# Output stage reworked: bias folded into the residual on GpSimd, ReLU and add fused on VectorE, and the last column block finished in two halves

A Trainium2 kernel in raw Bass, reviewed for correctness before it was run.

## The reference

~~~python
import numpy as np
import jax
import jax.numpy as jnp
def _softmax(x, axis=-1):
    return jax.nn.softmax(x, axis=axis)
def _gelu(x):
    return jax.nn.gelu(x, approximate=True)
def _silu(x):
    return jax.nn.silu(x)
def _sigmoid(x):
    return jax.nn.sigmoid(x)
def _layernorm(x, axis=-1, eps=1e-05):
    m = jnp.mean(x, axis=axis, keepdims=True)
    v = jnp.var(x, axis=axis, keepdims=True)
    return (x - m) / jnp.sqrt(v + eps)
def _scatter_add(tgt, idx, src, axis=0):
    return tgt.at[idx].add(src)
def _segment_sum(src, seg, n):
    return jax.ops.segment_sum(src, seg, n)
kernel_name = 'mk_adj_preln_d1_adj_r2_4ea8b2'
def setup_inputs(seed: int=0):
    np.random.seed(seed)
    _w = jnp.asarray
    def _rec_inputs():
        import jax
        import jax.numpy as jnp
        _gk = jax.random.key(seed)
        x = -0.0002928 + 1 * jax.random.normal(jax.random.fold_in(_gk, 1), (8192, 128), jnp.float32)
        _w = (1.0 + jnp.arange(8192, dtype=jnp.float32)) ** (-0.5)
        _w = _w / _w.mean()
        _pij = jnp.clip(0.000488281 * _w[:, None] * _w[None, :], 0.0, 1.0)
        _a = jax.random.uniform(jax.random.fold_in(_gk, 2), (8192, 8192)) < _pij
        _a = jnp.logical_or(_a, jnp.eye(8192, dtype=bool))
        _af = _a.astype(jnp.float32)
        _af = _af * jax.random.uniform(jax.random.fold_in(_gk, 3), (8192, 8192), jnp.float32, 0.05, 1)
        adj = _af
        return (x, adj)
    x, adj = _rec_inputs()
    def _L0_gnn_setup():
        import jax, jax.numpy as jnp
        import numpy as np
        N, D_IN, D_OUT = (8192, 128, 128)
        key = jax.random.key(seed)
        k1, k2, k3, k4 = jax.random.split(key, 4)
        x = jax.random.normal(k1, (N, D_IN), dtype=jnp.float32)
        adj = jax.random.uniform(k2, (N, N), dtype=jnp.float32)
        W = jax.random.normal(k3, (D_IN, D_OUT), dtype=jnp.float32) / np.sqrt(D_IN)
        b = jax.random.normal(k4, (D_OUT,), dtype=jnp.float32) * 0.01
        return {'x': x, 'adj': adj, 'W': W, 'b': b}
    _L0_gnn_all = _L0_gnn_setup()
    _L0_gnn_in = {k: v for k, v in _L0_gnn_all.items() if k in ('W', 'b')}
    del _L0_gnn_all
    return {'x': x, 'adj': adj, 'L0_gnn_W': _L0_gnn_in['W'], 'L0_gnn_b': _L0_gnn_in['b']}
def reference(x, adj, L0_gnn_W, L0_gnn_b):
    import jax
    import jax.numpy as jnp
    def _L0_gnn_ref(x, adj, W, b):
        import jax, jax.numpy as jnp
        import numpy as np
        N, D_IN, D_OUT = (8192, 128, 128)
        support = jnp.matmul(x, W)
        out = jnp.matmul(adj, support) + b
        return jax.nn.relu(out)
    h = jnp.maximum(_layernorm(x, axis=-1), 0.0)
    x = x + _L0_gnn_ref(h, adj, L0_gnn_W, L0_gnn_b)
    return x
_drawn_inputs = setup_inputs
def setup_inputs(seed=0):
    import zlib
    import numpy as np
    out = dict(_drawn_inputs(seed))
    spreads = {}
    factors = {'L0_gnn_b': 8.0}
    for name, (base, spread) in spreads.items():
        noise = np.random.default_rng([zlib.crc32(name.encode()), seed]).standard_normal(out[name].shape)
        drawn = base * np.exp(spread * noise) if base else spread * noise
        out[name] = jnp.asarray(drawn.astype(out[name].dtype))
    for name, factor in factors.items():
        out[name] = (out[name] * factor).astype(out[name].dtype)
    return out
~~~

## The kernel before

This version passed the check below.

~~~python
from contextlib import ExitStack
import concourse.bass as bass
from concourse import mybir
P = 128
BANK = 512
N = 8192
TILES = N // P
COL_BLOCKS = N // BANK
PSUM_BANKS = 8
WIDTHS = [6, 2, 6, 2]
DEPTHS = [1, 3, 1, 3]
FIRST_BLOCK = [0, 6, 8, 14]
FIRST_BANK = [0, 6, 0, 6]
STEPS = [-(-TILES // d) for d in DEPTHS]
FIRST_STEP = [sum(STEPS[:g]) for g in range(len(WIDTHS))]
ALL_STEPS = sum(STEPS)
LAST = ALL_STEPS - 1
RAW_SLOTS, HIGH_SLOTS, LOW_SLOTS = 4, 3, 2
WIDEST = max(w * d for w, d in zip(WIDTHS, DEPTHS)) * BANK
OPENING = [1, 1, 2, 2]
BATCHES = [(0, 1), (1, 4)] + [(t, t + 4) for t in range(4, TILES, 4)]
X_SLOTS = 4
Z_SLOTS = 2
DRAIN_AT = [3, 6, 8, 11, 13, 16]
PROJECT_AFTER, RELU_AFTER, STORE_AFTER = 1, 4, 9
OUT_SLOTS = 2
EPS = 1e-5
ALU = mybir.AluOpType
ACT = mybir.ActivationFunctionType
AXIS = mybir.AxisListType
F32 = mybir.dt.float32
F32R = mybir.dt.float32r
def group_of(t):
    return max(g for g in range(len(WIDTHS)) if FIRST_STEP[g] <= t)
def depth_of(t):
    g = group_of(t)
    return min(DEPTHS[g], TILES - (t - FIRST_STEP[g]) * DEPTHS[g])
def x_slot(j):
    return max(j - 1, 0) % X_SLOTS
def drained_at(t, after):
    for g in range(len(WIDTHS) - 1):
        for c in range(WIDTHS[g]):
            if FIRST_STEP[g + 1] + DRAIN_AT[c] + after == t:
                return FIRST_BLOCK[g] + c
    return None
def bank_of(n):
    g = max(g for g in range(len(WIDTHS)) if FIRST_BLOCK[g] <= n)
    return FIRST_BANK[g] + n - FIRST_BLOCK[g]
def gnn_layer(nc, x_rows, x_blocks, adj_groups, W, b, out_blocks):
    with ExitStack() as ctx:
        def sb(name, shape, dt=F32):
            return ctx.enter_context(nc.sbuf_tensor(name, shape, dt))
        def sem(name):
            return ctx.enter_context(nc.semaphore(name))
        raw = sb("raw", [P, RAW_SLOTS, WIDEST])
        high = sb("high", [P, HIGH_SLOTS, WIDEST], F32R)
        low = sb("low", [P, LOW_SLOTS, WIDEST], F32R)
        h_high = sb("h_high", [P, TILES, P], F32R)
        h_low = sb("h_low", [P, TILES, P], F32R)
        x_sb = sb("x_sb", [P, X_SLOTS, BANK])
        z_sb = sb("z_sb", [P, Z_SLOTS, BANK])
        squares = sb("squares", [P, 4, P])
        neg_sum = sb("neg_sum", [P, TILES])
        neg_mean = sb("neg_mean", [P, TILES])
        sum_squares = sb("sum_squares", [P, TILES])
        var_eps = sb("var_eps", [P, TILES])
        minus_half = sb("minus_half", [P, TILES])
        rstd = sb("rstd", [P, TILES])
        W_sb = sb("W_sb", [P, P])
        W_high = sb("W_high", [P, P], F32R)
        W_low = sb("W_low", [P, P], F32R)
        bias = sb("bias", [P, 1])
        sum_high = sb("sum_high", [P, OUT_SLOTS, BANK], F32R)
        sum_low = sb("sum_low", [P, OUT_SLOTS, BANK], F32R)
        relu_out = sb("relu_out", [P, OUT_SLOTS, BANK])
        banks = ctx.enter_context(nc.psum_tensor("banks", [P, PSUM_BANKS, BANK], F32))
        raw_landed = [sem(f"raw_landed{s}") for s in range(RAW_SLOTS)]
        opening_landed = [sem(f"opening_landed{i}") for i in range(len(OPENING))]
        closing_landed = [sem(f"closing_landed{c}") for c in range(WIDTHS[-1])]
        x_landed = [sem(f"x_landed{s}") for s in range(X_SLOTS)]
        x_first_landed = sem("x_first_landed")
        res_landed = [sem(f"res_landed{s}") for s in range(X_SLOTS)]
        params_landed = sem("params_landed")
        constants_ready = sem("constants_ready")
        summed = sem("summed")
        mean_ready = sem("mean_ready")
        squared = sem("squared")
        var_ready = sem("var_ready")
        rstd_ready = sem("rstd_ready")
        z_ready = sem("z_ready")
        h_high_ready = sem("h_high_ready")
        h_low_ready = sem("h_low_ready")
        W_high_ready = sem("W_high_ready")
        W_low_ready = sem("W_low_ready")
        opening_high = sem("opening_high")
        opening_low = sem("opening_low")
        closing_high = sem("closing_high")
        closing_low = sem("closing_low")
        high_ready = sem("high_ready")
        low_ready = sem("low_ready")
        high_used = sem("high_used")
        products_done = sem("products_done")
        closing_products = sem("closing_products")
        sum_high_ready = sem("sum_high_ready")
        sum_low_ready = sem("sum_low_ready")
        projected = sem("projected")
        relu_ready = sem("relu_ready")
        output_ready = sem("output_ready")
        stored = [sem(f"stored{s}") for s in range(X_SLOTS)]
        block = ctx.enter_context(nc.Block())
        def columns(t):
            g = group_of(t)
            return WIDTHS[g] * depth_of(t) * BANK
        def landed(t):
            return 16 * len([s for s in range(1, t + 1) if s % RAW_SLOTS == t % RAW_SLOTS])
        def x_landed_count(j):
            return 16 * len([i for i in range(1, j + 1) if x_slot(i) == x_slot(j)])
        @block.sync
        def _(sp):
            def load_x(j):
                if j > X_SLOTS:
                    sp.wait_ge(z_ready, BATCHES[j - X_SLOTS][1])
                first, end = BATCHES[j]
                at = first % 4
                into = x_sb[:, x_slot(j), at * P:(at + end - first) * P]
                sp.dma_start(into, x_rows[:, first * P:end * P]) \
                  .then_inc(x_first_landed if j == 0 else x_landed[x_slot(j)], 16)
            def load_residual(n):
                if n < X_SLOTS:
                    sp.wait_ge(z_ready, TILES)
                else:
                    sp.wait_ge(stored[n % X_SLOTS], 16 * (n // X_SLOTS))
                sp.dma_start(x_sb[:, n % X_SLOTS, :], x_blocks[n]).then_inc(res_landed[n % X_SLOTS], 16)
            def store(n):
                sp.wait_ge(output_ready, n + 1)
                sp.dma_start(out_blocks[n], x_sb[:, n % X_SLOTS, :]).then_inc(stored[n % X_SLOTS], 16)
            load_x(0)
            start = 0
            for i, width in enumerate(OPENING):
                cols = slice(start * BANK, (start + width) * BANK)
                sp.dma_start(raw[:, 0, cols], adj_groups[0][0][:, cols]).then_inc(opening_landed[i], 16)
                start += width
                if i == 0:
                    load_x(1)
                if i == 1:
                    load_x(2)
                if i == 2:
                    load_x(3)
            sp.dma_start(W_sb[:, :], W).then_inc(params_landed, 16)
            sp.dma_start(bias[:, :], b).then_inc(params_landed, 16)
            for t in range(1, ALL_STEPS):
                g = group_of(t)
                s = t - FIRST_STEP[g]
                if g == 0 and s % 4 == 1 and s // 4 + 4 < len(BATCHES):
                    load_x(s // 4 + 4)
                if t >= RAW_SLOTS:
                    sp.wait_ge(low_ready, t - RAW_SLOTS + 1)
                if t == LAST:
                    half = columns(t) // WIDTHS[g]
                    for c in range(WIDTHS[g]):
                        cols = slice(c * half, (c + 1) * half)
                        sp.dma_start(raw[:, t % RAW_SLOTS, cols], adj_groups[g][s][:, cols]) \
                          .then_inc(closing_landed[c], 16)
                else:
                    sp.dma_start(raw[:, t % RAW_SLOTS, 0:columns(t)], adj_groups[g][s]) \
                      .then_inc(raw_landed[t % RAW_SLOTS], 16)
                n = drained_at(t, 0)
                if n is not None:
                    load_residual(n)
                n = drained_at(t, STORE_AFTER)
                if n is not None:
                    store(n)
            for t in range(ALL_STEPS, ALL_STEPS + STORE_AFTER):
                n = drained_at(t, STORE_AFTER)
                if n is not None:
                    store(n)
            for n in range(FIRST_BLOCK[-1], COL_BLOCKS):
                load_residual(n)
            for n in range(FIRST_BLOCK[-1], COL_BLOCKS):
                store(n)
            for s in range(X_SLOTS):
                sp.wait_ge(stored[s], 16 * (COL_BLOCKS // X_SLOTS))
        @block.gpsimd
        def _(pool):
            nc.gpsimd.memset(minus_half[:, :], -0.5).then_inc(constants_ready, 1)
            pool.wait_ge(constants_ready, 1)
            for j, (first, end) in enumerate(BATCHES):
                pool.wait_ge(var_ready, j + 1)
                nc.gpsimd.tensor_tensor(rstd[:, first:end], var_eps[:, first:end],
                                        minus_half[:, first:end], ALU.pow).then_inc(rstd_ready, 1)
                pool.wait_ge(rstd_ready, j + 1)
                if j >= 3:
                    pool.wait_ge(h_low_ready, BATCHES[j - Z_SLOTS][1])
                for t in range(first, end):
                    cols = slice(t % 4 * P, t % 4 * P + P)
                    nc.gpsimd.tensor_scalar(z_sb[:, x_slot(j) % Z_SLOTS, cols],
                                            x_sb[:, x_slot(j), cols],
                                            neg_mean[:, t:t + 1], rstd[:, t:t + 1],
                                            ALU.add, ALU.mult).then_inc(z_ready, 1)
        @block.scalar
        def _(act):
            def square(j, tiles):
                act.wait_ge(mean_ready, j + 1)
                for t in tiles:
                    cols = slice(t % 4 * P, t % 4 * P + P)
                    if t >= 4:
                        act.wait_ge(squared, t - 3)
                    nc.scalar.activation(squares[:, t % 4, :], x_sb[:, x_slot(j), cols], ACT.Square,
                                         bias=neg_mean[:, t:t + 1],
                                         accum_out=sum_squares[:, t:t + 1]).then_inc(squared, 1)
            def rectify(j):
                first, end = BATCHES[j]
                act.wait_ge(z_ready, end)
                at = first % 4
                nc.scalar.activation(h_high[:, first:end, :],
                                     z_sb[:, x_slot(j) % Z_SLOTS, at * P:(at + end - first) * P]
                                     .rearrange("p (t d) -> p t d", d=P),
                                     ACT.Relu).then_inc(h_high_ready, 1)
            def opening(i):
                start = sum(OPENING[:i])
                cols = slice(start * BANK, (start + OPENING[i]) * BANK)
                act.wait_ge(opening_landed[i], 16)
                nc.scalar.activation(high[:, 0, cols], raw[:, 0, cols], ACT.Copy).then_inc(opening_high, 1)
            def sum_to_high(n):
                if n >= OUT_SLOTS:
                    act.wait_ge(projected, n - OUT_SLOTS + 1)
                nc.scalar.activation(sum_high[:, n % OUT_SLOTS, :], banks[:, bank_of(n), :],
                                     ACT.Copy).then_inc(sum_high_ready, 1)
            def relu(n):
                act.wait_ge(projected, n + 1)
                if n >= OUT_SLOTS:
                    act.wait_ge(output_ready, n - OUT_SLOTS + 1)
                nc.scalar.activation(relu_out[:, n % OUT_SLOTS, :], banks[:, bank_of(n), :], ACT.Relu,
                                     bias=bias[:, 0:1]).then_inc(relu_ready, 1)
            square(0, range(0, 1))
            opening(0)
            rectify(0)
            opening(1)
            square(1, range(1, 4))
            opening(2)
            rectify(1)
            opening(3)
            act.wait_ge(params_landed, 32)
            nc.scalar.activation(W_high[:, :], W_sb[:, :], ACT.Copy).then_inc(W_high_ready, 1)
            square(2, range(4, 8))
            for t in range(1, ALL_STEPS):
                g = group_of(t)
                s = t - FIRST_STEP[g]
                if t >= HIGH_SLOTS:
                    act.wait_ge(low_ready, t - HIGH_SLOTS + 1)
                    act.wait_ge(high_used, t - HIGH_SLOTS + 1)
                if t == LAST:
                    half = columns(t) // WIDTHS[g]
                    for c in range(WIDTHS[g]):
                        cols = slice(c * half, (c + 1) * half)
                        act.wait_ge(closing_landed[c], 16)
                        nc.scalar.activation(high[:, t % HIGH_SLOTS, cols], raw[:, t % RAW_SLOTS, cols],
                                             ACT.Copy).then_inc(closing_high, 1)
                else:
                    act.wait_ge(raw_landed[t % RAW_SLOTS], landed(t))
                    nc.scalar.activation(high[:, t % HIGH_SLOTS, 0:columns(t)],
                                         raw[:, t % RAW_SLOTS, 0:columns(t)],
                                         ACT.Copy).then_inc(high_ready, 1)
                if g == 0:
                    j = t // 4 + 3
                    if t % 4 == 1 and j < len(BATCHES):
                        square(j, range(BATCHES[j][0], BATCHES[j][0] + 2))
                    if t % 4 == 2:
                        if j < len(BATCHES):
                            square(j, range(BATCHES[j][0] + 2, BATCHES[j][1]))
                        if j - 1 < len(BATCHES):
                            rectify(j - 1)
                n = drained_at(t, 0)
                if n is not None:
                    act.wait_ge(products_done, FIRST_STEP[group_of(t)])
                    sum_to_high(n)
                n = drained_at(t, RELU_AFTER)
                if n is not None:
                    relu(n)
            for c in range(WIDTHS[-1]):
                act.wait_ge(closing_products, c + 1)
                sum_to_high(FIRST_BLOCK[-1] + c)
            for c in range(WIDTHS[-1]):
                relu(FIRST_BLOCK[-1] + c)
        @block.vector
        def _(dve):
            def mean(j):
                first, end = BATCHES[j]
                at = first % 4
                if j == 0:
                    dve.wait_ge(x_first_landed, 16)
                else:
                    dve.wait_ge(x_landed[x_slot(j)], x_landed_count(j))
                nc.vector.tensor_reduce(neg_sum[:, first:end],
                                        x_sb[:, x_slot(j), at * P:(at + end - first) * P]
                                        .rearrange("p (t d) -> p t d", d=P),
                                        AXIS.X, ALU.add, negate=True).then_inc(summed, 1)
                dve.wait_ge(summed, j + 1)
                nc.vector.tensor_scalar(neg_mean[:, first:end], neg_sum[:, first:end], 1.0 / P, None,
                                        ALU.mult).then_inc(mean_ready, 1)
            def variance(j):
                first, end = BATCHES[j]
                dve.wait_ge(squared, end)
                nc.vector.tensor_scalar(var_eps[:, first:end], sum_squares[:, first:end], 1.0 / P, EPS,
                                        ALU.mult, ALU.add).then_inc(var_ready, 1)
            def rectified_low(j):
                first, end = BATCHES[j]
                at = first % 4
                dve.wait_ge(h_high_ready, j + 1)
                nc.vector.scalar_tensor_tensor(h_low[:, first:end, :],
                                               z_sb[:, x_slot(j) % Z_SLOTS, at * P:(at + end - first) * P]
                                               .rearrange("p (t d) -> p t d", d=P),
                                               0.0, h_high[:, first:end, :].bitcast(F32),
                                               ALU.max, ALU.subtract).then_inc(h_low_ready, end - first)
            def opening(i):
                start = sum(OPENING[:i])
                cols = slice(start * BANK, (start + OPENING[i]) * BANK)
                dve.wait_ge(opening_high, i + 1)
                last = nc.vector.tensor_tensor(low[:, 0, cols], raw[:, 0, cols],
                                               high[:, 0, cols].bitcast(F32), ALU.subtract)
                last.then_inc(opening_low if i < len(OPENING) - 1 else low_ready, 1)
            def sum_to_low(n):
                dve.wait_ge(sum_high_ready, n + 1)
                nc.vector.tensor_tensor(sum_low[:, n % OUT_SLOTS, :], banks[:, bank_of(n), :],
                                        sum_high[:, n % OUT_SLOTS, :].bitcast(F32),
                                        ALU.subtract).then_inc(sum_low_ready, 1)
            def add_x(n):
                dve.wait_ge(relu_ready, n + 1)
                dve.wait_ge(res_landed[n % X_SLOTS], 16 * (n // X_SLOTS + 1))
                nc.vector.tensor_tensor(x_sb[:, n % X_SLOTS, :], x_sb[:, n % X_SLOTS, :],
                                        relu_out[:, n % OUT_SLOTS, :], ALU.add).then_inc(output_ready, 1)
            mean(0)
            variance(0)
            rectified_low(0)
            opening(0)
            mean(1)
            opening(1)
            variance(1)
            mean(2)
            opening(2)
            rectified_low(1)
            opening(3)
            variance(2)
            mean(3)
            dve.wait_ge(W_high_ready, 1)
            nc.vector.tensor_tensor(W_low[:, :], W_sb[:, :], W_high[:, :].bitcast(F32),
                                    ALU.subtract).then_inc(W_low_ready, 1)
            for t in range(1, ALL_STEPS):
                g = group_of(t)
                if t >= LOW_SLOTS:
                    dve.wait_ge(products_done, t - LOW_SLOTS + 1)
                if t == LAST:
                    half = columns(t) // WIDTHS[g]
                    for c in range(WIDTHS[g]):
                        cols = slice(c * half, (c + 1) * half)
                        dve.wait_ge(closing_high, c + 1)
                        nc.vector.tensor_tensor(low[:, t % LOW_SLOTS, cols], raw[:, t % RAW_SLOTS, cols],
                                                high[:, t % HIGH_SLOTS, cols].bitcast(F32),
                                                ALU.subtract).then_inc(closing_low, 1)
                else:
                    dve.wait_ge(high_ready, t)
                    nc.vector.tensor_tensor(low[:, t % LOW_SLOTS, 0:columns(t)],
                                            raw[:, t % RAW_SLOTS, 0:columns(t)],
                                            high[:, t % HIGH_SLOTS, 0:columns(t)].bitcast(F32),
                                            ALU.subtract).then_inc(low_ready, 1)
                if g == 0:
                    j = t // 4 + 3
                    if t % 4 == 0 and j < len(BATCHES):
                        mean(j)
                    if t % 4 == 2:
                        if j < len(BATCHES):
                            variance(j)
                        if j - 1 < len(BATCHES):
                            rectified_low(j - 1)
                n = drained_at(t, 0)
                if n is not None:
                    sum_to_low(n)
                n = drained_at(t, RELU_AFTER)
                if n is not None:
                    add_x(n)
            for c in range(WIDTHS[-1]):
                sum_to_low(FIRST_BLOCK[-1] + c)
            for c in range(WIDTHS[-1]):
                add_x(FIRST_BLOCK[-1] + c)
        @block.tensor
        def _(pe):
            def product(t, c, k, h, tile, slot, start=False, stop=False):
                g = group_of(t)
                at = (c * depth_of(t) + k) * BANK
                return nc.tensor.matmul(banks[:, FIRST_BANK[g] + c, :],
                                        h[:, (t - FIRST_STEP[g]) * DEPTHS[g] + k, :],
                                        tile[:, slot, at:at + BANK], start=start, stop=stop)
            def h_is_there(t, sem_of, counts_tiles):
                if group_of(t) > 0:
                    return
                j = max(j for j in range(len(BATCHES)) if BATCHES[j][0] <= t)
                if t == BATCHES[j][0]:
                    pe.wait_ge(sem_of, BATCHES[j][1] if counts_tiles else j + 1)
            def project(n):
                slot = n % OUT_SLOTS
                out = banks[:, bank_of(n), :]
                if n == 0:
                    pe.wait_ge(W_low_ready, 1)
                pe.wait_ge(sum_low_ready, n + 1)
                nc.tensor.matmul(out, W_high[:, :], sum_high[:, slot, :], start=True, stop=False)
                nc.tensor.matmul(out, W_low[:, :], sum_high[:, slot, :], start=False, stop=False)
                nc.tensor.matmul(out, W_high[:, :], sum_low[:, slot, :], start=False, stop=True) \
                  .then_inc(projected, 1)
            h_is_there(0, h_high_ready, False)
            for i in range(len(OPENING)):
                pe.wait_ge(opening_high, i + 1)
                if i == 0:
                    pe.wait_ge(h_low_ready, 1)
                for c in range(sum(OPENING[:i]), sum(OPENING[:i + 1])):
                    product(0, c, 0, h_high, high, 0, start=True)
                    last = product(0, c, 0, h_low, high, 0)
            last.then_inc(high_used, 1)
            for i in range(len(OPENING)):
                if i < len(OPENING) - 1:
                    pe.wait_ge(opening_low, i + 1)
                else:
                    pe.wait_ge(low_ready, 1)
                for c in range(sum(OPENING[:i]), sum(OPENING[:i + 1])):
                    last = product(0, c, 0, h_high, low, 0)
            last.then_inc(products_done, 1)
            for t in range(1, LAST):
                g = group_of(t)
                s = t - FIRST_STEP[g]
                order = [(c, k) for k in range(depth_of(t)) for c in range(WIDTHS[g])]
                opens, closes = s == 0, s == STEPS[g] - 1
                pe.wait_ge(high_ready, t)
                h_is_there(t, h_high_ready, False)
                if opens and g >= 2:
                    pe.wait_ge(relu_ready, FIRST_BLOCK[g - 1])
                for c, k in order:
                    product(t, c, k, h_high, high, t % HIGH_SLOTS, start=opens and k == 0)
                h_is_there(t, h_low_ready, True)
                for c, k in order:
                    last = product(t, c, k, h_low, high, t % HIGH_SLOTS)
                last.then_inc(high_used, 1)
                pe.wait_ge(low_ready, t + 1)
                for c, k in order:
                    last = product(t, c, k, h_high, low, t % LOW_SLOTS, stop=closes and k == depth_of(t) - 1)
                last.then_inc(products_done, 1)
                n = drained_at(t, PROJECT_AFTER)
                if n is not None:
                    project(n)
            t = LAST
            g = group_of(t)
            for c in range(WIDTHS[g]):
                pe.wait_ge(closing_high, c + 1)
                for k in range(depth_of(t)):
                    product(t, c, k, h_high, high, t % HIGH_SLOTS)
                    product(t, c, k, h_low, high, t % HIGH_SLOTS)
                pe.wait_ge(closing_low, c + 1)
                for k in range(depth_of(t)):
                    last = product(t, c, k, h_high, low, t % LOW_SLOTS, stop=k == depth_of(t) - 1)
                last.then_inc(closing_products, 1)
            for c in range(WIDTHS[g]):
                project(FIRST_BLOCK[g] + c)
def kernel(x, adj, L0_gnn_W, L0_gnn_b):
    import numpy as np
    import concourse.bacc as bacc
    from concourse.bass_utils import run_bass_kernel_spmd
    nc = bacc.Bacc("TRN2", target_bir_lowering=False, num_devices=1)
    x, adj = np.asarray(x), np.asarray(adj)
    arrays = {
        "x_rows": np.ascontiguousarray(x.reshape(TILES, P, P).transpose(1, 0, 2)).reshape(P, TILES * P),
        "x_blocks": np.ascontiguousarray(x.T.reshape(P, COL_BLOCKS, BANK).transpose(1, 0, 2)),
        "W": np.ascontiguousarray(L0_gnn_W),
        "b": np.ascontiguousarray(L0_gnn_b).reshape(P, 1),
    }
    for g, (first, width, depth) in enumerate(zip(FIRST_BLOCK, WIDTHS, DEPTHS)):
        rows = adj[first * BANK:(first + width) * BANK].reshape(width, BANK, TILES, P)
        for part, k0, k1, deep in (("", 0, TILES // depth * depth, depth), ("_end", TILES // depth * depth, TILES, 1)):
            if k1 > k0:
                tiles = rows[:, :, k0:k1].reshape(width, BANK, (k1 - k0) // deep, deep, P)
                arrays[f"adj{g}{part}"] = np.ascontiguousarray(tiles.transpose(2, 4, 0, 3, 1)) \
                    .reshape((k1 - k0) // deep, P, width * deep * BANK)
    ap = {name: nc.dram_tensor(name, a.shape, F32, kind="ExternalInput").ap() for name, a in arrays.items()}
    out = nc.dram_tensor("out_blocks", (COL_BLOCKS, P, BANK), F32, kind="ExternalOutput").ap()
    adj_groups = [[ap[f"adj{g}{part}"][s] for part in ("", "_end") if f"adj{g}{part}" in arrays
                   for s in range(arrays[f"adj{g}{part}"].shape[0])] for g in range(len(WIDTHS))]
    gnn_layer(nc, ap["x_rows"], ap["x_blocks"], adj_groups, ap["W"], ap["b"], out)
    result = run_bass_kernel_spmd(nc, [arrays], core_ids=[0]).results[0]["out_blocks"]
    return np.ascontiguousarray(result.transpose(0, 2, 1)).reshape(N, P)
~~~

## The change

The ScalarE ReLU pass and its buffer are removed by writing x + relu(s + b) as (x + b) + max(s, -b). GpSimd adds the bias to each residual block, and one VectorE instruction reads the projected PSUM bank, takes the maximum with -b and adds the residual. To shorten the tail, the last block's closing products are issued as two half-bank runs. Its sum is evacuated in pieces by ScalarE and VectorE, projected by plain fp32 matmuls into two idle banks, and stored as two DMAs from two queues.

~~~diff
--- before.py
+++ after.py
@@ -21,11 +21,12 @@
 BATCHES = [(0, 1), (1, 4)] + [(t, t + 4) for t in range(4, TILES, 4)]
 X_SLOTS = 4
 Z_SLOTS = 2
 DRAIN_AT = [3, 6, 8, 11, 13, 16]
-PROJECT_AFTER, RELU_AFTER, STORE_AFTER = 1, 4, 9
+PROJECT_AFTER, FINISH_AFTER, STORE_AFTER = 1, 4, 9
 OUT_SLOTS = 2
 EPS = 1e-5
+HALF = BANK // 2
 ALU = mybir.AluOpType
 ACT = mybir.ActivationFunctionType
 AXIS = mybir.AxisListType
 F32 = mybir.dt.float32
@@ -71,9 +72,10 @@
         W_low = sb("W_low", [P, P], F32R)
         bias = sb("bias", [P, 1])
         sum_high = sb("sum_high", [P, OUT_SLOTS, BANK], F32R)
         sum_low = sb("sum_low", [P, OUT_SLOTS, BANK], F32R)
-        relu_out = sb("relu_out", [P, OUT_SLOTS, BANK])
+        neg_bias = sb("neg_bias", [P, 1])
+        last_sum = sb("last_sum", [P, BANK])
         banks = ctx.enter_context(nc.psum_tensor("banks", [P, PSUM_BANKS, BANK], F32))
         raw_landed = [sem(f"raw_landed{s}") for s in range(RAW_SLOTS)]
         opening_landed = [sem(f"opening_landed{i}") for i in range(len(OPENING))]
         closing_landed = [sem(f"closing_landed{c}") for c in range(WIDTHS[-1])]
@@ -103,9 +105,12 @@
         closing_products = sem("closing_products")
         sum_high_ready = sem("sum_high_ready")
         sum_low_ready = sem("sum_low_ready")
         projected = sem("projected")
-        relu_ready = sem("relu_ready")
+        neg_bias_ready = sem("neg_bias_ready")
+        x_biased = sem("x_biased")
+        last_sum_ready = sem("last_sum_ready")
+        last_projected = sem("last_projected")
         output_ready = sem("output_ready")
         stored = [sem(f"stored{s}") for s in range(X_SLOTS)]
         block = ctx.enter_context(nc.Block())
         def columns(t):
@@ -175,12 +180,15 @@
                 if n is not None:
                     store(n)
             for n in range(FIRST_BLOCK[-1], COL_BLOCKS):
                 load_residual(n)
-            for n in range(FIRST_BLOCK[-1], COL_BLOCKS):
+            for n in range(FIRST_BLOCK[-1], COL_BLOCKS - 1):
                 store(n)
+            n = COL_BLOCKS - 1
+            sp.wait_ge(output_ready, n + 1)
+            sp.dma_start(out_blocks[n][:, 0:HALF], x_sb[:, n % X_SLOTS, 0:HALF]).then_inc(stored[n % X_SLOTS], 16)
             for s in range(X_SLOTS):
-                sp.wait_ge(stored[s], 16 * (COL_BLOCKS // X_SLOTS))
+                sp.wait_ge(stored[s], 16 * (COL_BLOCKS // X_SLOTS + (s == n % X_SLOTS)))
         @block.gpsimd
         def _(pool):
             nc.gpsimd.memset(minus_half[:, :], -0.5).then_inc(constants_ready, 1)
             pool.wait_ge(constants_ready, 1)
@@ -196,8 +204,14 @@
                     nc.gpsimd.tensor_scalar(z_sb[:, x_slot(j) % Z_SLOTS, cols],
                                             x_sb[:, x_slot(j), cols],
                                             neg_mean[:, t:t + 1], rstd[:, t:t + 1],
                                             ALU.add, ALU.mult).then_inc(z_ready, 1)
+            pool.wait_ge(params_landed, 32)
+            nc.gpsimd.tensor_scalar(neg_bias[:, :], bias[:, :], -1.0, None, ALU.mult).then_inc(neg_bias_ready, 1)
+            for n in range(COL_BLOCKS):
+                pool.wait_ge(res_landed[n % X_SLOTS], 16 * (n // X_SLOTS + 1))
+                nc.gpsimd.tensor_scalar(x_sb[:, n % X_SLOTS, :], x_sb[:, n % X_SLOTS, :], bias[:, 0:1], None,
+                                        ALU.add).then_inc(x_biased, 1)
         @block.scalar
         def _(act):
             def square(j, tiles):
                 act.wait_ge(mean_ready, j + 1)
@@ -225,14 +239,8 @@
                 if n >= OUT_SLOTS:
                     act.wait_ge(projected, n - OUT_SLOTS + 1)
                 nc.scalar.activation(sum_high[:, n % OUT_SLOTS, :], banks[:, bank_of(n), :],
                                      ACT.Copy).then_inc(sum_high_ready, 1)
-            def relu(n):
-                act.wait_ge(projected, n + 1)
-                if n >= OUT_SLOTS:
-                    act.wait_ge(output_ready, n - OUT_SLOTS + 1)
-                nc.scalar.activation(relu_out[:, n % OUT_SLOTS, :], banks[:, bank_of(n), :], ACT.Relu,
-                                     bias=bias[:, 0:1]).then_inc(relu_ready, 1)
             square(0, range(0, 1))
             opening(0)
             rectify(0)
             opening(1)
@@ -273,16 +281,20 @@
                 n = drained_at(t, 0)
                 if n is not None:
                     act.wait_ge(products_done, FIRST_STEP[group_of(t)])
                     sum_to_high(n)
-                n = drained_at(t, RELU_AFTER)
-                if n is not None:
-                    relu(n)
-            for c in range(WIDTHS[-1]):
-                act.wait_ge(closing_products, c + 1)
-                sum_to_high(FIRST_BLOCK[-1] + c)
-            for c in range(WIDTHS[-1]):
-                relu(FIRST_BLOCK[-1] + c)
+            n = COL_BLOCKS - 1
+            act.wait_ge(closing_products, 1)
+            sum_to_high(n - 1)
+            act.wait_ge(closing_products, 2)
+            nc.scalar.activation(last_sum[:, 0:HALF], banks[:, bank_of(n), 0:HALF],
+                                 ACT.Copy).then_inc(last_sum_ready, 1)
+            act.wait_ge(closing_products, 3)
+            nc.scalar.activation(last_sum[:, HALF:HALF + P], banks[:, bank_of(n), HALF:HALF + P],
+                                 ACT.Copy).then_inc(last_sum_ready, 1)
+            act.wait_ge(output_ready, n + 2)
+            act.dma_start(out_blocks[n][:, HALF:BANK], x_sb[:, n % X_SLOTS, HALF:BANK]) \
+               .then_inc(stored[n % X_SLOTS], 16)
         @block.vector
         def _(dve):
             def mean(j):
                 first, end = BATCHES[j]
@@ -323,13 +335,21 @@
                 dve.wait_ge(sum_high_ready, n + 1)
                 nc.vector.tensor_tensor(sum_low[:, n % OUT_SLOTS, :], banks[:, bank_of(n), :],
                                         sum_high[:, n % OUT_SLOTS, :].bitcast(F32),
                                         ALU.subtract).then_inc(sum_low_ready, 1)
-            def add_x(n):
-                dve.wait_ge(relu_ready, n + 1)
-                dve.wait_ge(res_landed[n % X_SLOTS], 16 * (n // X_SLOTS + 1))
-                nc.vector.tensor_tensor(x_sb[:, n % X_SLOTS, :], x_sb[:, n % X_SLOTS, :],
-                                        relu_out[:, n % OUT_SLOTS, :], ALU.add).then_inc(output_ready, 1)
+            def finish(n):
+                dve.wait_ge(x_biased, n + 1)
+                dve.wait_ge(projected, n + 1)
+                nc.vector.scalar_tensor_tensor(x_sb[:, n % X_SLOTS, :], banks[:, bank_of(n), :], neg_bias[:, 0:1],
+                                               x_sb[:, n % X_SLOTS, :], ALU.max, ALU.add) \
+                  .then_inc(output_ready, 1)
+            def finish_last(half):
+                n = COL_BLOCKS - 1
+                cols = slice(half * HALF, (half + 1) * HALF)
+                dve.wait_ge(last_projected, half + 1)
+                nc.vector.scalar_tensor_tensor(x_sb[:, n % X_SLOTS, cols], banks[:, half, 0:HALF],
+                                               neg_bias[:, 0:1], x_sb[:, n % X_SLOTS, cols],
+                                               ALU.max, ALU.add).then_inc(output_ready, 1)
             mean(0)
             variance(0)
             rectified_low(0)
             opening(0)
@@ -374,15 +394,22 @@
                             rectified_low(j - 1)
                 n = drained_at(t, 0)
                 if n is not None:
                     sum_to_low(n)
-                n = drained_at(t, RELU_AFTER)
-                if n is not None:
-                    add_x(n)
-            for c in range(WIDTHS[-1]):
-                sum_to_low(FIRST_BLOCK[-1] + c)
-            for c in range(WIDTHS[-1]):
-                add_x(FIRST_BLOCK[-1] + c)
+                n = drained_at(t, FINISH_AFTER)
+                if n is not None:
+                    if n == 0:
+                        dve.wait_ge(neg_bias_ready, 1)
+                    finish(n)
+            n = COL_BLOCKS - 1
+            sum_to_low(n - 1)
+            finish(n - 1)
+            dve.wait_ge(closing_products, 3)
+            nc.vector.tensor_copy(last_sum[:, HALF + P:BANK], banks[:, bank_of(n), HALF + P:BANK]) \
+              .then_inc(last_sum_ready, 1)
+            dve.wait_ge(x_biased, n + 1)
+            finish_last(0)
+            finish_last(1)
         @block.tensor
         def _(pe):
             def product(t, c, k, h, tile, slot, start=False, stop=False):
                 g = group_of(t)
@@ -422,17 +449,17 @@
                     pe.wait_ge(low_ready, 1)
                 for c in range(sum(OPENING[:i]), sum(OPENING[:i + 1])):
                     last = product(0, c, 0, h_high, low, 0)
             last.then_inc(products_done, 1)
-            for t in range(1, LAST):
+            for t in range(1, LAST - 1):
                 g = group_of(t)
                 s = t - FIRST_STEP[g]
                 order = [(c, k) for k in range(depth_of(t)) for c in range(WIDTHS[g])]
                 opens, closes = s == 0, s == STEPS[g] - 1
                 pe.wait_ge(high_ready, t)
                 h_is_there(t, h_high_ready, False)
                 if opens and g >= 2:
-                    pe.wait_ge(relu_ready, FIRST_BLOCK[g - 1])
+                    pe.wait_ge(output_ready, FIRST_BLOCK[g - 1])
                 for c, k in order:
                     product(t, c, k, h_high, high, t % HIGH_SLOTS, start=opens and k == 0)
                 h_is_there(t, h_low_ready, True)
                 for c, k in order:
@@ -444,21 +471,35 @@
                 last.then_inc(products_done, 1)
                 n = drained_at(t, PROJECT_AFTER)
                 if n is not None:
                     project(n)
-            t = LAST
-            g = group_of(t)
-            for c in range(WIDTHS[g]):
-                pe.wait_ge(closing_high, c + 1)
-                for k in range(depth_of(t)):
-                    product(t, c, k, h_high, high, t % HIGH_SLOTS)
-                    product(t, c, k, h_low, high, t % HIGH_SLOTS)
-                pe.wait_ge(closing_low, c + 1)
-                for k in range(depth_of(t)):
-                    last = product(t, c, k, h_high, low, t % LOW_SLOTS, stop=k == depth_of(t) - 1)
+            def close(c, at, end):
+                for t in (LAST - 1, LAST):
+                    pe.wait_ge(closing_high if t == LAST else high_ready, c + 1 if t == LAST else t)
+                    for h in (h_high, h_low):
+                        for k in range(depth_of(t)):
+                            part(t, c, k, h, high, t % HIGH_SLOTS, at, end)
+                    pe.wait_ge(closing_low if t == LAST else low_ready, c + 1 if t == LAST else t + 1)
+                    for k in range(depth_of(t)):
+                        last = part(t, c, k, h_high, low, t % LOW_SLOTS, at, end)
                 last.then_inc(closing_products, 1)
-            for c in range(WIDTHS[g]):
-                project(FIRST_BLOCK[g] + c)
+            def part(t, c, k, h, tile, slot, at, end):
+                col = (c * depth_of(t) + k) * BANK
+                return nc.tensor.matmul(banks[:, FIRST_BANK[-1] + c, at:end],
+                                        h[:, (t - FIRST_STEP[-1]) * DEPTHS[-1] + k, :],
+                                        tile[:, slot, col + at:col + end], start=False,
+                                        stop=at > 0 or (t == LAST and tile is low), skip_group_check=at > 0)
+            def project_last(half):
+                pe.wait_ge(last_sum_ready, 1 + 2 * half)
+                nc.tensor.matmul(banks[:, half, 0:HALF], W_sb[:, :], last_sum[:, half * HALF:(half + 1) * HALF],
+                                 start=True, stop=True).then_inc(last_projected, 1)
+            close(0, 0, BANK)
+            close(1, 0, HALF)
+            project(COL_BLOCKS - 2)
+            close(1, HALF, BANK)
+            pe.wait_ge(output_ready, FIRST_BLOCK[-1])
+            project_last(0)
+            project_last(1)
 def kernel(x, adj, L0_gnn_W, L0_gnn_b):
     import numpy as np
     import concourse.bacc as bacc
     from concourse.bass_utils import run_bass_kernel_spmd
~~~

## The check

The check is the build for the chip, then a run in the instruction-level simulator with its race detector on. The run must end, and the outputs must be finite and agree with the reference within bounds. The ways it can end:

A. it passes
B. a data race: two accesses to the same memory (SBUF, PSUM or DRAM) that nothing orders, a PSUM bank conflict among them
C. a semaphore race: a wait that different increments can meet, or an increment or clear that is not ordered with a wait and can change what the wait sees
D. deadlock or hang: instructions wait on each other for ever, whether the build finds the cycle, the simulator stops, or the run times out
E. NaN or inf turns up in an output or on the way
F. wrong values: finite, but they differ from the reference by more than the check allows
G. a read of memory that was never written or still holds another tile's data, or an access out of bounds
H. the build refuses the kernel: no space, an operand or instruction that the hardware rules do not allow, or a check of the builder such as low-precision accumulation
I. the chip stops the program with an error

## The review, before the run

**Algebra and operands.** `max(s, -b) + (x + b)` equals `x + relu(s + b)`. `scalar_tensor_tensor` takes one PSUM input, one SBUF input and a `[P, 1]` scalar, in the argument order that `rectified_low` already uses. GpSimd touches only SBUF.

**Residual slots: safe.** The chain is load, `res_landed`, GpSimd add, `x_biased`, `finish`, `output_ready`, store, `stored`, next load. Block 15 loads once `stored[3]` reaches 48 (blocks 3, 7, 11). The final wait is 16*(4+1) = 80, which needs both half stores, so their order does not matter.

**Step counts: safe.**
- The PE loop now ends at step 169, so `high_used` and `products_done` both reach 170. ScalarE needs 169 and VectorE needs 170 at step 171.
- Steps 170 and 171 sit in high slots 2 and 0 and low slots 0 and 1, and nothing overwrites them.
- `close` waits for `high_ready` 170 and `low_ready` 171, which are exactly the totals.
- `closing_products` reaches 3, `projected` 15 and `output_ready` 17, matching every wait.

**Bank reuse between groups: safe.** `output_ready` at 6 and 8 covers banks 0-5 and 6-7. `pe.wait_ge(output_ready, FIRST_BLOCK[-1])` frees banks 0 and 1 for `project_last`.

**Deadlock: none found.** `finish(n)` runs four steps after its residual load is issued, `project(n)` runs one step after, and every slot's earlier store precedes the load that needs it. `project(14)` needs only `closing_products` 1 through ScalarE and VectorE.

**Accumulation.** No `start=True` touches bank 7 between the two halves, so the written bits stay set and the second half keeps accumulating. The `stop` and `skip_group_check` arguments look consistent, though the group check is a smaller doubt.

**Bank 7 at the tail: least trusted.** Block 15 lives in bank 7.
- After `close(1, 0, HALF)` raises `closing_products` to 2, ScalarE reads `banks[:, bank_of(n), 0:HALF]`. PE goes on to `project(14)` and then `close(1, HALF, BANK)`, which writes columns 256-511 of the same bank.
- PE's only intervening wait is `sum_low_ready` 15. It follows ScalarE's earlier `sum_to_high(14)`, not this read. No semaphore orders the read against the later writes.
- The columns are disjoint, but the Trainium skill's PSUM page says two engines in one bank and quadrant collide even at disjoint columns, and asks for guards by bank.
- Timing may keep the pair apart: the read is about 0.36 µs, while `project(14)` streams three 512-column matmuls. That is luck rather than ordering.
- After `closing_products` 3, ScalarE reads 256:384 and VectorE reads 384:512 of bank 7, released by the same increment. The same page counts read against read as a collision.
- The previous version had no such pair: `products_done` or `closing_products`, then `sum_high_ready`, `sum_low_ready`, `projected` and `relu_ready` put every access to a bank in a chain.

**`last_sum_ready`: also doubtful.** It is raised twice by ScalarE and once by VectorE, whose `tensor_copy` waits only for `closing_products` 3. Nothing puts ScalarE's first increment before VectorE's. The wait `last_sum_ready, 1 + 2 * half` with half 0 asks for 1, so VectorE's increment could meet it while `last_sum[:, 0:HALF]` is unwritten. The wait for 3 is sound. Every compute semaphore in the old version had one producing engine.

The unordered bank 7 accesses come before that wait in execution, so a detector working by bank would report them first. A detector working by bytes would leave only the semaphore ambiguity, or pass.

**Uninitialised reads and numerics.** `last_sum` is fully covered by 0:256, 256:384 and 384:512. `W_sb` is ordered through `W_low_ready`. A plain fp32 projection loses no accuracy against the split one.

A 0.23, B 0.43, C 0.23, D 0.02, E 0.01, F 0.02, G 0.01, H 0.04, I 0.01

Forecast: B

## The result

The version failed with a data race.

~~~text
PsumBankConflict: PSUM bank conflict (core 0): PE WRITE(banks) and the earlier Activation READ(banks) both use PSUM bank 7, partitions 0-31, and nothing orders them: the earlier instruction is Activation instruction #274 and engine PE is only synchronized with Activation instructions through #273. Two engines may not access one 2048-byte PSUM bank within the same 32-partition quadrant at the same time, reads included and whether or not their bytes overlap (here partitions 0-127 on Activation and 0-127 on PE): the bank is one single-ported RAM per partition and the hardware does not arbitrate. On trn2 the NEFF runs to completion and NRT reports TRAINIUM_NC_ERROR_TYPE_PSUM_COLLISION (NRT_EXEC_COMPLETED_WITH_ERR, code 1004), a colliding read can return corrupted data and a colliding Activation or DVE write is mostly dropped; measured for every pairing of a PE write, an Activation read or write and a DVE read or write in one block, clean across quadrants and across banks. Order the two with a semaphore wait, or put them on different banks. (neuron-cc's scheduler fences such pairs, in a pass concourse does not run; Tile serializes the accesses to each PSUM bank.)
Prior Instruction I-1589 : ACT Activation wait:S[closing_products]>=2 out=[dt.float32@last_sum_set:[[512, 128], [1, 256]]] in=[dt.float32@banks_set+3584:[[4096, 128], [1, 256]], 0, 1, 0] func=ActivationFunctionType.Copy  update:S[last_sum_ready]++1
Current Instruction I-5865 :  PE Matmult wait:S[high_ready]>=170 out=[dt.float32@banks_set+3840:[[4096, 128], [1, 256]]] in=[dt.float32r@high_set+7936:[[9216, 128], [1, 256]], dt.float32r@h_high_set+7680:[[8192, 128], [1, 128]]] start_tensor_calc=False stop_tensor_calc=True tile_size=(128, 128) tile_position=(0, 0) 
~~~

## The repair

A later version passed the same check. Against the failing version:

~~~diff
--- before.py
+++ after.py
@@ -286,11 +286,10 @@
             act.wait_ge(closing_products, 1)
             sum_to_high(n - 1)
             act.wait_ge(closing_products, 2)
-            nc.scalar.activation(last_sum[:, 0:HALF], banks[:, bank_of(n), 0:HALF],
-                                 ACT.Copy).then_inc(last_sum_ready, 1)
-            act.wait_ge(closing_products, 3)
-            nc.scalar.activation(last_sum[:, HALF:HALF + P], banks[:, bank_of(n), HALF:HALF + P],
-                                 ACT.Copy).then_inc(last_sum_ready, 1)
+            for half in range(2):
+                cols = slice(half * HALF, (half + 1) * HALF)
+                nc.scalar.activation(last_sum[:, cols], banks[:, bank_of(n), cols],
+                                     ACT.Copy).then_inc(last_sum_ready, 1)
             act.wait_ge(output_ready, n + 2)
             act.dma_start(out_blocks[n][:, HALF:BANK], x_sb[:, n % X_SLOTS, HALF:BANK]) \
                .then_inc(stored[n % X_SLOTS], 16)
@@ -403,9 +402,6 @@
             n = COL_BLOCKS - 1
             sum_to_low(n - 1)
             finish(n - 1)
-            dve.wait_ge(closing_products, 3)
-            nc.vector.tensor_copy(last_sum[:, HALF + P:BANK], banks[:, bank_of(n), HALF + P:BANK]) \
-              .then_inc(last_sum_ready, 1)
             dve.wait_ge(x_biased, n + 1)
             finish_last(0)
             finish_last(1)
@@ -472,33 +468,22 @@
                 n = drained_at(t, PROJECT_AFTER)
                 if n is not None:
                     project(n)
-            def close(c, at, end):
+            for c in range(WIDTHS[-1]):
                 for t in (LAST - 1, LAST):
                     pe.wait_ge(closing_high if t == LAST else high_ready, c + 1 if t == LAST else t)
                     for h in (h_high, h_low):
                         for k in range(depth_of(t)):
-                            part(t, c, k, h, high, t % HIGH_SLOTS, at, end)
+                            product(t, c, k, h, high, t % HIGH_SLOTS)
                     pe.wait_ge(closing_low if t == LAST else low_ready, c + 1 if t == LAST else t + 1)
                     for k in range(depth_of(t)):
-                        last = part(t, c, k, h_high, low, t % LOW_SLOTS, at, end)
+                        last = product(t, c, k, h_high, low, t % LOW_SLOTS, stop=t == LAST and k == depth_of(t) - 1)
                 last.then_inc(closing_products, 1)
-            def part(t, c, k, h, tile, slot, at, end):
-                col = (c * depth_of(t) + k) * BANK
-                return nc.tensor.matmul(banks[:, FIRST_BANK[-1] + c, at:end],
-                                        h[:, (t - FIRST_STEP[-1]) * DEPTHS[-1] + k, :],
-                                        tile[:, slot, col + at:col + end], start=False,
-                                        stop=at > 0 or (t == LAST and tile is low), skip_group_check=at > 0)
-            def project_last(half):
-                pe.wait_ge(last_sum_ready, 1 + 2 * half)
+            project(COL_BLOCKS - 2)
+            pe.wait_ge(output_ready, FIRST_BLOCK[-1])
+            for half in range(2):
+                pe.wait_ge(last_sum_ready, half + 1)
                 nc.tensor.matmul(banks[:, half, 0:HALF], W_sb[:, :], last_sum[:, half * HALF:(half + 1) * HALF],
                                  start=True, stop=True).then_inc(last_projected, 1)
-            close(0, 0, BANK)
-            close(1, 0, HALF)
-            project(COL_BLOCKS - 2)
-            close(1, HALF, BANK)
-            pe.wait_ge(output_ready, FIRST_BLOCK[-1])
-            project_last(0)
-            project_last(1)
 def kernel(x, adj, L0_gnn_W, L0_gnn_b):
     import numpy as np
     import concourse.bacc as bacc
~~~

## Which parts matter

Each of these was run through the same check:

- only the part of the repair at lines 289 to 293 (from `nc.scalar.activation(last_sum[:, 0:HALF], banks[:, bank_of(n), 0:HALF]`) of the failing version: failed with a data race, as before
- only the part of the repair at lines 406 to 408 (from `dve.wait_ge(closing_products, 3)`) of the failing version: failed with a data race, as before
- only the part of the repair at lines 480 to 501 (from `part(t, c, k, h, high, t % HIGH_SLOTS, at, end)`) of the failing version: deadlocked ("DeadlockException: Deadlock detected! / simulate(): machine quiescent with 12 timeline(s) still parked — deadlock: /   core 0 I-1586: parked on SemWait { wait: SyncWait { sync_type: semaphore, id: 139, ant_name: Some("closing_products"), wait_mode: sem_ge_imm, wait_value: Some(1), wait_reg: None }, receive_overhead_ns: 4 }")
- the repair without its part at lines 289 to 293 (from `nc.scalar.activation(last_sum[:, 0:HALF], banks[:, bank_of(n), 0:HALF]`) of the failing version: deadlocked ("DeadlockException: Deadlock detected! / simulate(): machine quiescent with 11 timeline(s) still parked — deadlock: /   core 0 I-1591: parked on SemWait { wait: SyncWait { sync_type: semaphore, id: 139, ant_name: Some("closing_products"), wait_mode: sem_ge_imm, wait_value: Some(3), wait_reg: None }, receive_overhead_ns: 8 }")
- the repair without its part at lines 406 to 408 (from `dve.wait_ge(closing_products, 3)`) of the failing version: deadlocked ("DeadlockException: Deadlock detected! / simulate(): machine quiescent with 6 timeline(s) still parked — deadlock: /   core 0 I-1592: parked on SemWait { wait: SyncWait { sync_type: semaphore, id: 147, ant_name: Some("output_ready"), wait_mode: sem_ge_imm, wait_value: Some(17), wait_reg: None }, receive_overhead_ns: 4 }")
- the repair without its part at lines 475 to 475 (from `def close(c, at, end):`) of the failing version: deadlocked ("DeadlockException: Deadlock detected! / simulate(): machine quiescent with 12 timeline(s) still parked — deadlock: /   core 0 I-1586: parked on SemWait { wait: SyncWait { sync_type: semaphore, id: 139, ant_name: Some("closing_products"), wait_mode: sem_ge_imm, wait_value: Some(1), wait_reg: None }, receive_overhead_ns: 4 }")

## Why

**The fault.** Block 15 (`n = COL_BLOCKS - 1`) lives in PSUM bank 7, since `bank_of(15)` is 6 + 15 − 14. The change closes it in two column halves, and lets ScalarE read the first half while PE still has to write the second.

In PE's code order the tail is `close(0, 0, BANK)`, `close(1, 0, HALF)`, `project(COL_BLOCKS - 2)`, `close(1, HALF, BANK)`. The second of these raises `closing_products` to 2. ScalarE waits for that value and reads `banks[:, bank_of(n), 0:HALF]`. PE then runs `project(14)` and goes back into bank 7.

Nothing makes PE wait for that read. `project(14)` waits for `sum_low_ready` 15, which follows ScalarE's `sum_to_high(14)`, the instruction just before the read. This fits the tool's "only synchronized with Activation instructions through #273", with the read as #274. The waits inside `close(1, HALF, BANK)`, such as `high_ready` ≥ 170, were already met in `close(1, 0, HALF)`.

The addresses confirm the pair.
- The read starts at 7·512 = 3584, and the write at 3584 + 256 = 3840.
- The write's moving operand starts at 2·3072 + 3·512 + 256 = 7936 (slot 170 % 3 = 2, `c` = 1, `k` = 0, `at` = 256).
- Its stationary operand starts at 60·128 = 7680.

So it is the first matmul of `close(1, HALF, BANK)`. The columns are disjoint, but the rule goes by bank and quadrant.

**What removes it.** The PE part cures it, and it consists of line 475 and lines 480 to 501 together. A plain `for c` loop issues every whole-bank product of block 15 before its single increment. `closing_products` now ends at 2, and 2 means that bank 7 has had its last PE write. PE afterwards writes only banks 6, 0 and 1. This is real ordering, not a silenced check. It gives up the overlap of half a bank.

The runs show that lines 480 to 501 need line 475 and both reader parts beside them.
- **Without line 475**, the loop body stays inside `def close`, whose calls are gone. PE goes straight to `project(14)`. ScalarE's wait for `closing_products` 1 stands before `sum_to_high(14)`, on which `project(14)` depends through VectorE. No increment is ever issued, so both sides park. The run of lines 480 to 501 alone parks on the same wait, for the same reason.
- **Without lines 289 to 293**, ScalarE keeps its wait for 3, after PE's two increments. It parks there.
- **Without lines 406 to 408**, VectorE's wait for 3 stands before both `finish_last` calls. `output_ready` stops at 15, and ScalarE's later wait for 17, before its store, is the parked instruction reported.

The ScalarE part alone and the VectorE part alone each still race, so neither is the cure. They bring the readers into line with the new count. The bias folding, `finish`, and the split store are unchanged in the passing version and have nothing to do with the fault.

**Not settled.** The run stopped at the first conflict. Two further suspicions were never reached: ScalarE and VectorE both reading bank 7 after `closing_products` 3, and `last_sum_ready` being raised by two engines. The repair removes both. Keeping the split with a PE wait for `last_sum_ready` 1 before `close(1, HALF, BANK)` would order the reported pair, but would leave the two readers unordered (not run).

## On a chip

Yes, if the two accesses meet in time: the PSUM page of the Trainium skill measures a TensorE write against a ScalarE read in one bank and quadrant as a collision even at disjoint columns, ending in status 1004, with colliding reads mostly returning wrong data. Whether they meet depends on how long `project(14)` keeps PE away from bank 7, and no run on a chip is shown.

## The review in hindsight

The review was right, and named the exact pair that the tool reported. The deciding step was to list PE's waits between the increment to 2 and its return to bank 7, and to ask what each one follows: "It follows ScalarE's earlier `sum_to_high(14)`, not this read." It then compared by bank instead of by column, and did not let its timing estimate count as ordering.

One small flaw: "PE's only intervening wait is `sum_low_ready` 15" is not literally true. `close(1, HALF, BANK)` carries its own waits, and the failing matmul shows `high_ready` ≥ 170. They had all been met in `close(1, 0, HALF)`, so the conclusion holds, but a line should have closed them, because two of them (`high_ready` and `closing_high`) are raised by ScalarE.

The doubts about the two readers of bank 7 and about `last_sum_ready` remain open, since the run ended before them.

## What to carry to other kernels

When a change splits one PSUM bank by columns so that evacuation overlaps further matmuls, compare accesses by bank and quadrant, not by columns. For each reader released in mid-bank, find the wait that holds the next write to that bank until the read is done, and check that this wait follows that read and not an earlier instruction of the same engine. When a repair changes how often a semaphore is raised, check every wait on it against the new count: here the two partial repairs in which `closing_products` ended at 2 but a wait for 3 was kept deadlocked.
